# A change to a kernel

A Trainium2 kernel in raw Bass. Each change is traced through the code before it is run; then its result is given, and at the end why.

## The inputs

From the reference program:

~~~python
kernel_name = 'mk_seq_postln_d1_jaxref_r4_b9f589'
~~~

The reference program's inputs, by name, type and shape:

~~~text
L0_attn_x: float32 [4, 1024, 256]
L0_attn_W_in: float32 [1024, 256]
L0_attn_conv_w: float32 [512, 1, 4]
L0_attn_conv_b: float32 [512]
L0_attn_W_x: float32 [33, 512]
L0_attn_W_dt: float32 [512, 1]
L0_attn_b_dt: float32 [512]
L0_attn_A_log: float32 [16]
L0_attn_D: float32 [512]
L0_attn_W_out: float32 [256, 512]
L0_ffn_router_w: float32 [8, 256]
L0_ffn_expert_w1: float32 [8, 1024, 256]
L0_ffn_expert_b1: float32 [8, 1024]
L0_ffn_expert_w2: float32 [8, 256, 1024]
L0_ffn_expert_b2: float32 [8, 256]
~~~

## The kernel

This version passes the check below. Parts that the changes do not touch are left out, as marked.

~~~python
from contextlib import ExitStack
import numpy as np
import concourse.bass as bass
from concourse import mybir
ALU = mybir.AluOpType
ACT = mybir.ActivationFunctionType
AXX = mybir.AxisListType.X
F32 = mybir.dt.float32
I32 = mybir.dt.int32
U32 = mybir.dt.uint32
F32R = mybir.dt.float32r
P = 128
SEQS, SEQ, DIM = 4, 1024, 256
INNER, STATE, TAPS = 512, 16, 4
FF, EXPERTS, TOPK = 1024, 8, 2
TOKENS = SEQS * SEQ
T = 512
BLOCKS = TOKENS // T
HALVES = SEQ // T
KC = DIM // P
EC = INNER // P
TT = T // P
ROW = DIM + 4
REGION = TOKENS + P
SLOTS = TOKENS * TOPK // P + EXPERTS - 1
TRASH = TOKENS * TOPK
EPS = 1e-5
S_RING = 4
P_RING = 3
B_RING = 3
C_RING = 2
C_LAG = 2
DA_RING = 3
PIECES, PW = 16, 256
W_LOADS = 4
W_RING = 3
Y_RING = 4
X_RING = 4
POOL_DBX = [1] * STATE
POOL_HC = [0] * STATE
def hold(eng, held):
    eng.sem_inc(held, 1)
def setup(nc, d, t):
    with ExitStack() as ctx:
        loaded = ctx.enter_context(nc.semaphore("setup_loaded"))
        pool_done = ctx.enter_context(nc.semaphore("setup_pool"))
        exp_done = ctx.enter_context(nc.semaphore("setup_exp"))
        dve_done = ctx.enter_context(nc.semaphore("setup_dve"))
        block = ctx.enter_context(nc.Block())
        loads = [(t.w_in, d.w_in.rearrange("(k p) n -> p k n", p=P)),
                 (t.conv_w, d.conv_w), (t.conv_b, d.conv_b),
                 (t.w_x, d.w_x.rearrange("(c p) n -> p c n", p=P)),
                 (t.w_dt, d.w_dt), (t.dt_col, d.dt_col), (t.b_dt, d.b_dt),
                 (t.neg_a, d.a_log.partition_broadcast(P)),
                 (t.d_col, d.d_skip),
                 (t.w_out, d.w_out.rearrange("(c p) n -> p c n", p=P)),
                 (t.router, d.router.rearrange("(k p) n -> p k n", p=P))]
        @block.sync
        def _(sp):
            for dst, src in loads:
                sp.dma_start(dst[:], src).then_inc(loaded, 16)
        @block.gpsimd
        def _(pool):
            nc.gpsimd.memset(t.ident[:], 0.0).then_inc(pool_done, 1)
            nc.gpsimd.memset(t.before[:], 1.0).then_inc(pool_done, 1)
            nc.gpsimd.memset(t.ones[:], 1.0).then_inc(pool_done, 1)
            nc.gpsimd.memset(t.minus_half[:], -0.5).then_inc(pool_done, 1)
            nc.gpsimd.iota(t.iota_e[:], pattern=[[1, EXPERTS]], base=0, channel_multiplier=0).then_inc(pool_done, 1)
            nc.gpsimd.iota(t.iota_t[:], pattern=[[2 * P, TT]], base=0, channel_multiplier=2).then_inc(pool_done, 1)
            pool.wait_ge(pool_done, 6)
            nc.gpsimd.affine_select(out=t.ident[:], in_=t.ident[:], compare_op=ALU.not_equal, fill=1.0, base=0,
                                    pattern=[[-1, P]], channel_multiplier=1).then_inc(pool_done, 1)
            nc.gpsimd.affine_select(out=t.before[:], in_=t.before[:], compare_op=ALU.is_gt, fill=0.0, base=0,
                                    pattern=[[1, P]], channel_multiplier=-1).then_inc(pool_done, 1)
        @block.scalar
        def _(act):
            act.wait_ge(loaded, 16 * len(loads))
            nc.scalar.activation(t.neg_a[:], t.neg_a[:], ACT.Exp).then_inc(exp_done, 1)
        @block.vector
        def _(dve):
            nc.vector.memset(t.zeros[:], 0.0)
            nc.vector.memset(t.base[:], 0.0)
            dve.wait_ge(pool_done, 8)
            nc.vector.tensor_copy(t.iota_ef[:], t.iota_e[:])
            nc.vector.tensor_copy(t.token2[:], t.iota_t[:])
            dve.wait_ge(exp_done, 1)
            nc.vector.tensor_scalar(t.neg_a[:], t.neg_a[:], -1.0, None, ALU.mult)
            for c in range(EC):
                nc.vector.tensor_scalar(t.diag_d[:, c, :], t.ident[:], t.d_col[:, c:c + 1], None, ALU.mult)
                nc.vector.tensor_scalar(t.w_xdt[:, c, :], t.ones[:], t.dt_col[:, c:c + 1], None, ALU.mult)
            nc.vector.memset(t.xp[:, :, T:T + TAPS - 1], 0.0).then_inc(dve_done, 1)
            dve.wait_ge(dve_done, 1)
def mamba(nc, d, t):
    with ExitStack() as ctx:
        def sb(name, shape, dt=F32):
            return ctx.enter_context(nc.sbuf_tensor(name, shape, dt))
        def ps(name, shape):
            return ctx.enter_context(nc.psum_tensor(name, shape, F32))
        def sem(name):
            return ctx.enter_context(nc.semaphore(name))
        x_t = sb("x_t", [P, 2, KC, T])
        x_tok = sb("x_tok", [P, TT, DIM])
        xc = sb("xc", [P, 2, EC, T])
        dt = sb("dt", [P, 2, EC, T])
        u = sb("u", [P, 2, EC, T])
        ssm = sb("ssm", [2 * STATE, T])
        cut = [0]
        def view(*shape):
            size = int(np.prod(shape))
            at, cut[0] = cut[0], cut[0] + size
            assert cut[0] <= t.arena.shape[1]
            names = "abcd"[:len(shape)]
            return t.arena[:, at:at + size].rearrange(
                f"p ({' '.join(names)}) -> p {' '.join(names)}", **dict(zip(names, shape)))
        scan = view(S_RING, EC, T + 1)
        assert cut[0] >= PIECES * 2 * PW
        prod = view(P_RING, EC, T)
        decay = view(DA_RING, EC, T + 1)
        raw = view(2, PW)
        parts = view(2, 2, PW)
        b_row = view(B_RING, T)
        c_row = view(C_RING, T)
        carry = sb("carry", [P, STATE, EC])
        ys = sb("ys", [P, EC, T])
        xrow = sb("xrow", [P, 2, TT, ROW])
        x1_t = sb("x1_t", [P, TT, KC, P])
        stats = sb("stats", [P, TT, 6])
        mv = sb("mv", [P, TT, 2])
        var = sb("var", [P, 2 * TT])
        rstd = sb("rstd", [P, TT])
        shift = sb("shift", [P, TT])
        logit = sb("logit", [P, TT, EXPERTS])
        ex = sb("ex", [P, TT, EXPERTS])
        mx = sb("mx", [P, TT])
        top = sb("top", [P, TT, 8])
        idx = sb("idx", [P, TT, 8], U32)
        wk = sb("wk", [P, TT, TOPK])
        ek = sb("ek", [P, TT, TOPK])
        onehot = sb("onehot", [P, TT, TOPK, EXPERTS])
        member = sb("member", [P, TT + 1, EXPERTS])
        rank = sb("rank", [P, TT, EXPERTS])
        rk = sb("rk", [P, TT, TOPK])
        pos = sb("pos", [P, 2, TT, TOPK], U32)
        MAX_J = TOKENS // P
        cut[0] = S_RING * EC * (T + 1)
        thresholds_i = view(MAX_J).bitcast(I32)
        slot_i = view(SLOTS).bitcast(I32)
        tail_i = view(EXPERTS).bitcast(I32)
        pad_i = view(1).bitcast(I32)
        thresholds = view(MAX_J)
        over = view(EXPERTS, MAX_J)
        n_slots = view(EXPERTS)
        ends = view(EXPERTS)
        passed = view(SLOTS, EXPERTS)
        slot_start = view(SLOTS)
        slot_valid = view(SLOTS)
        tail_f = view(EXPERTS)
        tail_row = view(ROW)
        assert cut[0] <= (S_RING + P_RING) * EC * T
        y_ps = ps("y_ps", [P, EC, T])
        in_ps = ps("in_ps", [P, 2, T])
        aux_ps = ps("aux_ps", [P, T])
        out_ps = ps("out_ps", [P, 2, DIM])
        xt_loaded = [sem(f"xt_loaded{k}") for k in range(2)]
        xtok_loaded = sem("xtok_loaded")
        inproj_done = sem("inproj_done")
        halo_done = sem("halo_done")
        xp_done = sem("xp_done")
        tap_done = sem("tap_done")
        silu_done = sem("silu_done")
        ssm_ps_done = sem("ssm_ps_done")
        ssm_done = sem("ssm_done")
        bc_stored = sem("bc_stored")
        b_loaded = [sem(f"b_loaded{k}") for k in range(B_RING)]
        c_loaded = [sem(f"c_loaded{k}") for k in range(C_RING)]
        z_done = sem("z_done")
        z_read = sem("z_read")
        ln_done = sem("ln_done")
        dt_done = sem("dt_done")
        u_done = sem("u_done")
        carried_in = sem("carried_in")
        carried_out = sem("carried_out")
        decay_done = sem("decay_done")
        dbx_pool, dbx_dve = sem("dbx_pool"), sem("dbx_dve")
        hc_pool, hc_dve = sem("hc_pool"), sem("hc_dve")
        scan_done = sem("scan_done")
        sum_done = sem("sum_done")
        ys_done = sem("ys_done")
        outproj_done = sem("outproj_done")
        pre_done = sem("pre_done")
        stats_done = sem("stats_done")
        norm_chain = sem("norm_chain")
        rstd_done = sem("rstd_done")
        x1_done = sem("x1_done")
        x1_stored = [sem(f"x1_stored{k}") for k in range(2)]
        turned = sem("turned")
        turned_read = sem("turned_read")
        logit_ps_done = sem("logit_ps_done")
        logit_done = sem("logit_done")
        route = sem("route")
        shifted = sem("shifted")
        place_chain = sem("place_chain")
        ex_done = sem("ex_done")
        member_done = sem("member_done")
        rank_ps_done = sem("rank_ps_done")
        rank_read = sem("rank_read")
        pos_done = sem("pos_done")
        early_sent = [sem(f"early_sent{k}") for k in range(2)]
        late_sent = [sem(f"late_sent{k}") for k in range(2)]
        early_free = sem("early_free")
        late_free = sem("late_free")
        cut_done = sem("cut_done")
        made = sem("made")
        chain = sem("chain")
        tails_known = sem("tails_known")
        tails_stored = sem("tails_stored")
        first_loaded = sem("first_loaded")
        raw_loaded = [sem(f"raw_loaded{k}") for k in range(2)]
        high_done = sem("high_done")
        low_done = sem("low_done")
        parts_stored = [sem(f"parts_stored{k}") for k in range(2)]
        held_sp, held_act, held_dve, held_pool = sem("held_sp"), sem("held_act"), sem("held_dve"), sem("held_pool")
        block = ctx.enter_context(nc.Block())
        n_pd, n_ph = sum(POOL_DBX), sum(POOL_HC)
        def earlier(i, n, k):
            return (i, n - k) if n >= k else (i - 1, n - k + STATE)
        def slot_before(i, n, ring):
            return (i, n - ring) if n >= ring else (i - 1, max(m for m in range(STATE) if m % ring == n))
        def known_past(i):
            return not isinstance(i, int) or i >= 0
        def wait_dbx(eng, i, n):
            if not known_past(i):
                return
            if POOL_DBX[n]:
                eng.wait_ge(dbx_pool, n_pd * i + sum(POOL_DBX[:n + 1]))
            else:
                eng.wait_ge(dbx_dve, (STATE - n_pd) * i + n + 1 - sum(POOL_DBX[:n + 1]))
        def wait_hc(eng, i, n):
            if not known_past(i):
                return
            if POOL_HC[n]:
                eng.wait_ge(hc_pool, n_ph * i + sum(POOL_HC[:n + 1]))
            else:
                eng.wait_ge(hc_dve, (STATE - n_ph) * i + n + 1 - sum(POOL_HC[:n + 1]))
        def wait_past(eng, s, per, i, n):
            if known_past(i):
                eng.wait_ge(s, per * i + n)
        def wait_row(eng, loaded, i, n):
            ring = len(loaded)
            a_block = len(range(n % ring, STATE, ring))
            eng.wait_ge(loaded[n % ring], 16 * a_block * i + 16 * (n // ring + 1))
# ... lines 252 to 263 left out
        def store_tails(eng, experts):
            eng.wait_ge(tails_known, 1)
            for e in experts:
                row = eng.value_load(t.tail_at[0:1, e:e + 1], min_val=0, max_val=EXPERTS * REGION)
                eng.dma_start(d.rows[bass.ds(row, P), :], tail_row[:]).then_inc(tails_stored, 16)
        @block.sync
        def _(sp):
            def step(i, half, scans, front, back, place):
                f, r, fp, rp = i + 1, i - 1, 1 - half, 1 - half
                if front:
                    wait_past(sp, sum_done, STATE, f - 2, KC * EC + 2)
                    hold(sp, held_sp)
                    sp.dma_start(x_t[:, fp], d.x_t[f]).then_inc(xt_loaded[fp], 16)
                if back:
                    wait_past(sp, pre_done, TT, r - 1, TT)
                    hold(sp, held_sp)
                    sp.dma_start(x_tok[:], d.x_tok[r]).then_inc(xtok_loaded, 16)
                def load_b(n):
                    if n == 0:
                        sp.wait_ge(bc_stored, 16 * i + 16)
                        hold(sp, held_sp)
                    wait_dbx(sp, *slot_before(i, n, B_RING))
                    hold(sp, held_sp)
                    sp.dma_start(b_row[:, n % B_RING], d.bc[i, n, :].partition_broadcast(P))\
                        .then_inc(b_loaded[n % B_RING], 16)
                def load_c(i, n):
                    wait_hc(sp, *earlier(i, n, C_RING))
                    hold(sp, held_sp)
                    sp.dma_start(c_row[:, n % C_RING], d.bc[i, STATE + n, :].partition_broadcast(P))\
                        .then_inc(c_loaded[n % C_RING], 16)
                for n in range(STATE):
                    if back and n < C_LAG:
                        load_c(i - 1, n - C_LAG + STATE)
                    if scans:
                        if n >= C_LAG:
                            load_c(i, n - C_LAG)
                        load_b(n)
# ... lines 301 to 351 left out
                def sum_states(n):
                    wait_hc(pe, i, n)
                    if n == 0:
                        wait_past(pe, ys_done, 1, i - 1, 1)
                    for c in range(EC):
                        last = nc.tensor.matmul(y_ps[:, c, :], t.ident[:], prod[:, n % P_RING, c, :],
                                                start=(n == 0), stop=(n == STATE - 1))
                    last.then_inc(sum_done, 1)
# ... lines 360 to 386 left out
                def logits():
                    pe.wait_ge(turned_read, 2 * (i - 2) + 2)
                    for j in range(TT):
                        for k in range(KC):
                            last = nc.tensor.matmul(aux_ps[:, j * EXPERTS:(j + 1) * EXPERTS], x1_t[:, j, k, :],
                                                    t.router[:, k, :], start=(k == 0), stop=(k == KC - 1))
                    last.then_inc(logit_ps_done, 1)
# ... lines 394 to 434 left out
                def halo():
                    wait_past(act, tap_done, (TAPS - 1) * EC, f - 1, (TAPS - 1) * EC)
                    wait_past(act, dt_done, 1, f - 1, 1)
                    src = t.xp[:, :, T:T + TAPS - 1] if fp == 1 else t.zeros[:, :, 0:TAPS - 1]
                    nc.scalar.copy(t.xp[:, :, 0:TAPS - 1], src).then_inc(halo_done, 1)
# ... lines 440 to 448 left out
                def silu():
                    act.wait_ge(tap_done, (TAPS - 1) * EC * (f + 1))
                    nc.scalar.activation(xc[:, fp], xc[:, fp], ACT.Silu).then_inc(silu_done, 1)
                def ssm_out():
                    act.wait_ge(ssm_ps_done, f + 1)
                    wait_past(act, bc_stored, 16, f - 1, 16)
                    nc.scalar.copy(ssm[:], aux_ps[0:2 * STATE, :]).then_inc(ssm_done, 1)
                    act.wait_ge(ssm_done, f + 1)
                    hold(act, held_act)
                    act.dma_start(d.bc[f], ssm[:]).then_inc(bc_stored, 16)
                def normed():
                    act.wait_ge(rstd_done, 2 * (r + 1))
                    for j in range(TT):
                        nc.scalar.activation(xrow[:, 1 - half, j, 0:DIM], xrow[:, 1 - half, j, 0:DIM], ACT.Identity,
                                             bias=shift[:, j:j + 1], scale=rstd[:, j:j + 1]).then_inc(x1_done, 1)
                def store_x1():
                    act.wait_ge(x1_done, TT * r + TT)
                    hold(act, held_act)
                    act.dma_start(d.x1[r], xrow[:, 1 - half, :, 0:DIM]).then_inc(x1_stored[1 - half], 16)
                def z_parts(c):
                    act.wait_ge(z_done, f + 1)
                    if c == 0:
                        wait_past(act, decay_done, STATE, f - 2, STATE)
                    nc.scalar.activation(t.xp[:, c, 0:T], in_ps[:, 0, :], ACT.Abs,
                                         bias=t.b_dt[:, c:c + 1], scale=t.w_dt[:, c:c + 1]).then_inc(z_read, 1)
                    nc.scalar.activation(dt[:, fp, c, :], in_ps[:, 0, :], ACT.Relu,
                                         bias=t.b_dt[:, c:c + 1], scale=t.w_dt[:, c:c + 1]).then_inc(z_read, 1)
                def soft_tail():
                    act.wait_ge(z_read, 2 * EC * (f + 1))
                    nc.scalar.activation(t.xp[:, :, 0:T], t.xp[:, :, 0:T], ACT.Exp, scale=-1.0).then_inc(ln_done, 1)
                    act.wait_ge(ln_done, 2 * f + 1)
                    nc.scalar.activation(t.xp[:, :, 0:T], t.xp[:, :, 0:T], ACT.Ln, bias=t.ones[:, 0:1])\
                        .then_inc(ln_done, 1)
                def carry_in(n):
                    wait_hc(act, *earlier(i, n, S_RING))
                    if par == 1:
                        act.wait_ge(carried_out, STATE * ((i - 1) // 2) + n + 1 if isinstance(i, int)
                                    else 8 * (i - 1) + n + 1)
                    src = carry[:, n, :].unsqueeze(2) if par == 1 else t.zeros[:, :, 0:1]
                    nc.scalar.copy(scan[:, n % S_RING, :, 0:1], src).then_inc(carried_in, 1)
                def carry_out(n):
                    act.wait_ge(scan_done, STATE * i + n + 1)
                    nc.scalar.copy(carry[:, n, :].unsqueeze(2), scan[:, n % S_RING, :, T:T + 1])\
                        .then_inc(carried_out, 1)
                def decays(n):
                    if n == 0:
                        act.wait_ge(dt_done, i + 1)
                    wait_past(act, scan_done, STATE, *[(a, b + 1) for a, b in [slot_before(i, n, DA_RING)]][0])
                    nc.scalar.activation(decay[:, n % DA_RING, :, 1:], dt[:, par], ACT.Exp,
                                         scale=t.neg_a[:, n:n + 1]).then_inc(decay_done, 1)
                def y_silu():
                    act.wait_ge(sum_done, STATE * (r + 1))
                    wait_past(act, outproj_done, 2, r - 1, 2)
                    nc.scalar.activation(ys[:], y_ps[:], ACT.Silu).then_inc(ys_done, 1)
                def turned_out(h):
                    act.wait_ge(turned, 2 * (i - 2) + h + 1)
                    wait_past(act, logit_ps_done, 1, i - 3, 1)
                    nc.scalar.copy(x1_t[:, 2 * h:2 * h + 2].rearrange("p j k q -> p (j k q)"),
                                   in_ps[:, 1, :] if h == 0 else aux_ps[:])\
                        .then_inc(turned_read, 1)
                def router_exp():
                    act.wait_ge(shifted, i - 1)
                    nc.scalar.activation(ex[:], ex[:], ACT.Exp).then_inc(ex_done, 1)
# ... lines 512 to 520 left out
                def high_part(n):
                    act.wait_ge(raw_loaded[n % 2], 8 * PIECES * i + 16 * (n // 2) + 16)
                    if not isinstance(i, int) or PIECES * i + n >= 2:
                        act.wait_ge(parts_stored[n % 2], 8 * PIECES * i + 16 * (n // 2))
                    nc.scalar.copy(parts[:, n % 2, 0].bitcast(F32R), raw[:, n % 2]).then_inc(high_done, 1)
# ... lines 526 to 581 left out
        LINKS = 11
        PLACE_LINKS = 6
        @block.vector
        def _(dve):
            def step(i, half, scans, front, back, place):
# ... lines 587 to 594 left out
                    nc.vector.scalar_tensor_tensor(out=xc[:, fp, c, :], in0=src, scalar=t.conv_w[:, c, col:col + 1],
                                                   in1=xc[:, fp, c, :], op0=ALU.mult, op1=ALU.add)\
                        .then_inc(tap_done, 1)
                def step_sizes():
                    dve.wait_ge(ln_done, 2 * f + 2)
                    nc.vector.tensor_tensor(dt[:, fp], dt[:, fp], t.xp[:, :, 0:T], ALU.add).then_inc(dt_done, 1)
                    dve.wait_ge(dt_done, f + 1)
                    wait_dbx(dve, f - 2, STATE - 1)
                    nc.vector.tensor_tensor(u[:, fp], dt[:, fp], xc[:, fp], ALU.mult).then_inc(u_done, 1)
                def dbx(n):
                    wait_row(dve, b_loaded, i, n)
                    dve.wait_ge(carried_in, STATE * i + n + 1)
                    dve.wait_ge(u_done, i + 1)
                    nc.vector.tensor_tensor(scan[:, n % S_RING, :, 1:], u[:, par],
                                            b_row[:, n % B_RING:n % B_RING + 1, :].broadcast_to([P, EC, T]), ALU.mult)\
                        .then_inc(dbx_dve, 1)
                def hc(n):
                    wait_row(dve, c_loaded, i, n)
                    dve.wait_ge(scan_done, STATE * i + n + 1)
                    wait_past(dve, sum_done, STATE, *[(a, b + 1) for a, b in [slot_before(i, n, P_RING)]][0])
                    nc.vector.tensor_tensor(prod[:, n % P_RING], scan[:, n % S_RING, :, 1:],
                                            c_row[:, n % C_RING:n % C_RING + 1, :].broadcast_to([P, EC, T]), ALU.mult)\
                        .then_inc(hc_dve, 1)
                def recurrence(n):
                    dve.wait_ge(decay_done, STATE * i + n + 1)
                    dve.wait_ge(carried_in, STATE * i + n + 1)
                    wait_dbx(dve, i, n)
                    line = scan[:, n % S_RING].rearrange("p c t -> p (c t)")
                    nc.vector.tensor_tensor_scan(line, decay[:, n % DA_RING].rearrange("p c t -> p (c t)"), line,
                                                 0.0, ALU.mult, ALU.add).then_inc(scan_done, 1)
                def residual(j):
                    dve.wait_ge(outproj_done, 2 * r + j // 2 + 1)
                    if j == 0:
                        dve.wait_ge(xtok_loaded, 16 * (r + 1))
                        dve.wait_ge(x1_stored[rp], 8 * (r - rp) + 16)
                        dve.wait_ge(early_free, r + 1)
                    if j == 2:
                        dve.wait_ge(late_free, r + 1)
                    nc.vector.tensor_tensor(xrow[:, rp, j, 0:DIM], out_ps[:, j % 2, :], x_tok[:, j, :], ALU.add)\
                        .then_inc(pre_done, 1)
                def moments(j):
                    dve.wait_ge(pre_done, TT * r + j + 1)
                    nc.vector.bn_stats(stats[:, j, :], xrow[:, rp, j, 0:DIM]).then_inc(stats_done, 1)
                def variance():
                    dve.wait_ge(stats_done, TT * (r + 1))
                    wait_past(dve, x1_done, TT, r - 1, TT)
                    hold(dve, held_dve)
                    for j in range(TT):
                        last = nc.vector.bn_aggr(mv[:, j, :], stats[:, j, :])
                    last.then_inc(norm_chain, 1)
                    dve.wait_ge(norm_chain, 2 * r + 1)
                    nc.vector.tensor_scalar(var[:, TT:], mv[:, :, 0], -1.0, None, ALU.mult)
                    nc.vector.tensor_scalar(var[:, 0:TT], mv[:, :, 1], EPS, None, ALU.add).then_inc(norm_chain, 1)
                links, placed = [0], [0]
                def link(ins):
                    links[0] += 1
                    ins.then_inc(route, 1)
                    dve.wait_ge(route, LINKS * (i - 2) + links[0])
                def place_link(ins):
                    placed[0] += 1
                    ins.then_inc(place_chain, 1)
                    dve.wait_ge(place_chain, PLACE_LINKS * (i - 2) + placed[0])
                def router_shift():
                    dve.wait_ge(logit_ps_done, i - 1)
                    nc.vector.tensor_copy(logit[:].rearrange("p j e -> p (j e)"),
                                          aux_ps[:, 0:TT * EXPERTS]).then_inc(logit_done, 1)
                    dve.wait_ge(logit_done, i - 1)
                    link(nc.vector.tensor_reduce(mx[:], logit[:], AXX, ALU.max))
                    nc.vector.tensor_tensor(ex[:], logit[:], mx[:].unsqueeze(2).broadcast_to([P, TT, EXPERTS]),
                                            ALU.subtract).then_inc(shifted, 1)
                def router_top():
                    dve.wait_ge(ex_done, i - 1)
                    link(nc.vector.tensor_reduce(mx[:], ex[:], AXX, ALU.add))
                    link(nc.vector.reciprocal(mx[:], mx[:]))
                    link(nc.vector.tensor_tensor(ex[:], ex[:], mx[:].unsqueeze(2).broadcast_to([P, TT, EXPERTS]),
                                                 ALU.mult))
                    hold(dve, held_dve)
                    for j in range(TT):
                        last = nc.vector.max(top[:, j, :], ex[:, j, :])
                    link(last)
                    hold(dve, held_dve)
                    for j in range(TT):
                        last = nc.vector.max_index(idx[:, j, :], top[:, j, :], ex[:, j, :])
                    link(last)
                    link(nc.vector.scalar_tensor_tensor(out=mx[:], in0=top[:, :, 0], scalar=1e-9, in1=top[:, :, 1],
                                                        op0=ALU.add, op1=ALU.add))
                    link(nc.vector.reciprocal(mx[:], mx[:]))
                    link(nc.vector.tensor_tensor(wk[:], top[:, :, 0:TOPK],
                                                 mx[:].unsqueeze(2).broadcast_to([P, TT, TOPK]), ALU.mult))
                    link(nc.vector.tensor_copy(ek[:], idx[:, :, 0:TOPK]))
                    link(nc.vector.tensor_tensor(
                        onehot[:].rearrange("p j k e -> p (j k) e"),
                        t.iota_ef[:].unsqueeze(1).broadcast_to([P, TT * TOPK, EXPERTS]),
                        ek[:].rearrange("p j k -> p (j k)").unsqueeze(2).broadcast_to([P, TT * TOPK, EXPERTS]),
                        ALU.is_equal))
                    nc.vector.tensor_tensor(member[:, 0:TT], onehot[:, :, 0, :], onehot[:, :, 1, :], ALU.add)\
                        .then_inc(member_done, 1)
                    assert links[0] == LINKS, links
                def router_place():
                    dve.wait_ge(rank_ps_done, i - 1)
                    place_link(nc.vector.tensor_tensor(rank[:], out_ps[:, 0, 0:TT * EXPERTS].rearrange("p (j e) -> p j e",
                                                                                                e=EXPERTS),
                                                 t.base[:].unsqueeze(1).broadcast_to([P, TT, EXPERTS]), ALU.add))
                    nc.vector.tensor_tensor(t.base[:], t.base[:], out_ps[:, 0, TT * EXPERTS:(TT + 1) * EXPERTS],
                                            ALU.add).then_inc(rank_read, 1)
                    for k in range(TOPK):
                        place_link(nc.vector.tensor_tensor(onehot[:, :, k, :], onehot[:, :, k, :], rank[:], ALU.mult))
                    place_link(nc.vector.tensor_reduce(rk[:], onehot[:], AXX, ALU.add))
                    place_link(nc.vector.scalar_tensor_tensor(out=rk[:], in0=ek[:], scalar=float(REGION), in1=rk[:],
                                                        op0=ALU.mult, op1=ALU.add))
                    nc.vector.tensor_copy(pos[:, par], rk[:])
                    nc.vector.tensor_copy(xrow[:, par, :, DIM:DIM + 2], wk[:, :, 0:1].broadcast_to([P, TT, 2]))
                    nc.vector.tensor_copy(xrow[:, par, :, DIM + 2], wk[:, :, 1])
                    dve.wait_ge(rank_read, i - 1)
                    place_link(nc.vector.tensor_copy(xrow[:, par, :, DIM + 3], t.token2[:]))
                    nc.vector.tensor_copy(xrow[:, par, :, DIM + 1], ek[:, :, 0])
                    nc.vector.tensor_scalar(t.token2[:], t.token2[:], float(TOPK * T), None, ALU.add)\
                        .then_inc(pos_done, 1)
                    dve.wait_ge(pos_done, i - 1)
                    assert placed[0] == PLACE_LINKS, placed
                for n in range(STATE):
                    if scans:
                        if not POOL_DBX[n]:
                            dbx(n)
                        recurrence(n)
                        if n >= 1 and not POOL_HC[n - 1]:
                            hc(n - 1)
                    if place and n == 3:
                        router_shift()
                    if front:
                        if 4 <= n <= 7:
                            for k in range(1, TAPS):
                                tap(n - 4, k)
                    if back and (n == 5 or n == 9):
                        for j in range(2) if n == 5 else range(2, TT):
                            residual(j)
                        for j in range(2) if n == 5 else range(2, TT):
                            moments(j)
                    if place and n == 8:
                        router_top()
                    if back:
                        if n == 10:
                            variance()
                    if place and n == 13:
                        router_place()
                    if front and n == 14:
                        step_sizes()
                if scans and not POOL_HC[STATE - 1]:
                    hc(STATE - 1)
            def tables():
                links = [0]
                def link(ins):
                    links[0] += 1
                    ins.then_inc(chain, 1)
                    dve.wait_ge(chain, links[0])
                dve.wait_ge(made, 4)
                dve.wait_ge(sum_done, STATE * BLOCKS)
                link(nc.vector.tensor_copy(tail_f[:], tail_i[:]))
                link(nc.vector.memset(tail_row[:], 0.0))
                link(nc.vector.memset(tail_row[:, DIM + 1:DIM + 2], -1.0))
                link(nc.vector.tensor_copy(tail_row[:, DIM + 3:DIM + 4], pad_i[:]))
                link(nc.vector.tensor_tensor(tail_f[:], tail_f[:], t.base[:], ALU.add))
                nc.vector.tensor_copy(t.tail_at[:], tail_f[:]).then_inc(tails_known, 1)
                link(nc.vector.tensor_copy(thresholds[:], thresholds_i[:]))
                link(nc.vector.tensor_copy(t.slot_f[:], slot_i[:]))
                link(nc.vector.tensor_tensor(over[:], t.base[:].unsqueeze(2).broadcast_to([P, EXPERTS, MAX_J]),
                                             thresholds[:].unsqueeze(1).broadcast_to([P, EXPERTS, MAX_J]), ALU.is_gt))
                link(nc.vector.tensor_reduce(n_slots[:], over[:], AXX, ALU.add))
                link(nc.vector.tensor_tensor_scan(ends[:], t.ones[:, 0:EXPERTS], n_slots[:], 0.0, ALU.mult, ALU.add))
                link(nc.vector.tensor_tensor(passed[:], t.slot_f[:].unsqueeze(2).broadcast_to([P, SLOTS, EXPERTS]),
                                             ends[:].unsqueeze(1).broadcast_to([P, SLOTS, EXPERTS]), ALU.is_ge))
                link(nc.vector.tensor_reduce(t.slot_e[:], passed[:], AXX, ALU.add))
                link(nc.vector.tensor_tensor(passed[:], passed[:],
                                             n_slots[:].unsqueeze(1).broadcast_to([P, SLOTS, EXPERTS]), ALU.mult))
                link(nc.vector.tensor_reduce(slot_start[:], passed[:], AXX, ALU.add))
                link(nc.vector.tensor_scalar(slot_valid[:], t.slot_e[:], float(EXPERTS), None, ALU.is_lt))
                link(nc.vector.tensor_tensor(slot_start[:], t.slot_f[:], slot_start[:], ALU.subtract))
                link(nc.vector.tensor_scalar(slot_start[:], slot_start[:], float(P), None, ALU.mult))
                link(nc.vector.scalar_tensor_tensor(out=slot_start[:], in0=t.slot_e[:], scalar=float(REGION),
                                                    in1=slot_start[:], op0=ALU.mult, op1=ALU.add))
                link(nc.vector.tensor_tensor(slot_start[:], slot_start[:], slot_valid[:], ALU.mult))
                link(nc.vector.tensor_scalar(t.slot_e[:], t.slot_e[:], float(EXPERTS - 1), None, ALU.min))
                link(nc.vector.tensor_scalar(slot_valid[:], slot_valid[:], -float(EXPERTS * REGION),
                                             float(EXPERTS * REGION), ALU.mult, ALU.add))
                link(nc.vector.tensor_tensor(slot_start[:], slot_start[:], slot_valid[:], ALU.add))
                link(nc.vector.tensor_scalar(t.slot_f[:], t.slot_f[:], float(P), None, ALU.mult))
                link(nc.vector.tensor_copy(t.slot_ei[:], t.slot_e[:]))
                link(nc.vector.tensor_scalar(t.ends_i[:], ends[:], 1.0, None, ALU.add))
                link(nc.vector.tensor_copy(t.slot_row[:], slot_start[:]))
            nc.vector.memset(member[:, TT, :], 0.0)
            for k in range(DA_RING):
                nc.vector.memset(decay[:, k, :, 0:1], 0.0).then_inc(cut_done, 1)
            dve.wait_ge(cut_done, DA_RING)
            steps(dve, step)
            tables()
        @block.gpsimd
        def _(pool):
            def step(i, half, scans, front, back, place):
                f, r, par, rp = i + 1, i - 1, half, 1 - half
                def dbx(n):
                    if n == 0:
                        pool.wait_ge(u_done, i + 1)
                    wait_row(pool, b_loaded, i, n)
                    pool.wait_ge(carried_in, STATE * i + n + 1)
                    nc.gpsimd.tensor_tensor(scan[:, n % S_RING, :, 1:], u[:, par],
                                            b_row[:, n % B_RING:n % B_RING + 1, :].broadcast_to([P, EC, T]), ALU.mult)\
                        .then_inc(dbx_pool, 1)
                def hc(n):
                    wait_row(pool, c_loaded, i, n)
                    pool.wait_ge(scan_done, STATE * i + n + 1)
                    wait_past(pool, sum_done, STATE, *[(a, b + 1) for a, b in [slot_before(i, n, P_RING)]][0])
                    nc.gpsimd.tensor_tensor(prod[:, n % P_RING], scan[:, n % S_RING, :, 1:],
                                            c_row[:, n % C_RING:n % C_RING + 1, :].broadcast_to([P, EC, T]), ALU.mult)\
                        .then_inc(hc_pool, 1)
                def rstds():
                    pool.wait_ge(norm_chain, 2 * r + 2)
                    nc.gpsimd.tensor_tensor(rstd[:], var[:, 0:TT], t.minus_half[:], ALU.pow).then_inc(rstd_done, 1)
                    pool.wait_ge(rstd_done, 2 * r + 1)
                    nc.gpsimd.tensor_tensor(shift[:], var[:, TT:], rstd[:], ALU.mult).then_inc(rstd_done, 1)
                def low_part(a, n):
                    pool.wait_ge(high_done, PIECES * a + n + 1)
                    nc.gpsimd.tensor_tensor(parts[:, n % 2, 1].bitcast(F32R), raw[:, n % 2], parts[:, n % 2, 0],
                                            ALU.subtract).then_inc(low_done, 1)
                def send_rows(b, k, j):
                    if j == 0:
                        pool.wait_ge(pos_done, b + 1)
                        pool.wait_ge(x1_done, TT * (b + 1))
                        hold(pool, held_pool)
                    for c in range(TOPK):
                        pool.indirect_dma_start(
                            out=d.rows, out_offset=bass.IndirectOffsetOnAxis(ap=pos[:, k, j, c:c + 1], axis=0),
                            in_=xrow[:, k, j, :], in_offset=None)\
                            .then_inc((early_sent if j < TT // 2 else late_sent)[k], 16)
                def sent(sems, free):
                    pool.wait_ge(sems[rp], 4 * TT * TOPK * (i - 3 - rp) + 8 * TT * TOPK)
                    pool.sem_inc(free, 1)
                if isinstance(i, int) and i == BLOCKS + 1:
                    pool.wait_ge(sum_done, STATE * BLOCKS)
                    for out, pattern, base, channel in ((thresholds_i, [[P, MAX_J]], 0, 0), (slot_i, [[1, SLOTS]], 0, 0),
                                                        (tail_i, [[REGION, EXPERTS]], 0, 0), (pad_i, [[0, 1]], TRASH - 1, 1)):
                        nc.gpsimd.iota(out, pattern=pattern, base=base, channel_multiplier=channel).then_inc(made, 1)
                for n in range(STATE):
                    if scans:
                        if POOL_DBX[n]:
                            dbx(n)
                        if n >= 1 and POOL_HC[n - 1]:
                            hc(n - 1)
                    if (scans and n >= 1) or (n == 0 and back):
                        low_part(*earlier(i, n, 1))
                    if not isinstance(i, int) or i >= 3:
                        if n == 2:
                            sent(early_sent, early_free)
                        if n == 5:
                            send_rows(i - 3, rp, 2)
                        if n == 6:
                            send_rows(i - 3, rp, 3)
                        if n == 7:
                            sent(late_sent, late_free)
                    if back and n == 12:
                        rstds()
                    if place and n >= 14:
                        send_rows(i - 2, par, n - 14)
                if scans and POOL_HC[STATE - 1]:
                    hc(STATE - 1)
            pool.sem_inc(early_free, 2)
            pool.sem_inc(late_free, 2)
            steps(pool, step)
            for j in range(2, TT):
                for c in range(TOPK):
                    pool.indirect_dma_start(
                        out=d.rows, out_offset=bass.IndirectOffsetOnAxis(ap=pos[:, 1, j, c:c + 1], axis=0),
                        in_=xrow[:, 1, j, :], in_offset=None).then_inc(late_sent[1], 16)
            for k in range(2):
                pool.wait_ge(early_sent[k], 8 * TT * TOPK * BLOCKS // 2)
                pool.wait_ge(late_sent[k], 8 * TT * TOPK * BLOCKS // 2)
def experts(nc, d, t):
    with ExitStack() as ctx:
        def sb(name, shape, dt=F32):
            return ctx.enter_context(nc.sbuf_tensor(name, shape, dt))
        def ps(name, shape):
            return ctx.enter_context(nc.psum_tensor(name, shape, F32))
        def sem(name):
            return ctx.enter_context(nc.semaphore(name))
        b1 = sb("b1", [P, EXPERTS, FF])
        b2 = sb("b2", [P, EXPERTS, DIM])
        FC = FF // P
        tags = sb("tags", [P, Y_RING, 6])
        dest = sb("dest", [P, Y_RING], U32)
        xg = sb("xg", [P, X_RING, ROW])
        xg_t = sb("xg_t", [P, 2, 2, KC, P], F32R)
        h = sb("h", [P, FF])
        h_t = sb("h_t", [P, FC, P])
        h_parts = sb("h_parts", [P, 2, FC, P], F32R)
        y = sb("y", [P, Y_RING, DIM])
        xt_ps = ps("xt_ps", [P, T])
        h_ps = ps("h_ps", [P, 2, T])
        ht_ps = ps("ht_ps", [P, FC, P])
        y_ps2 = ps("y_ps2", [P, 2, T])
        w_r = t.w.bitcast(F32R)
        w_loaded = [sem(f"w_loaded{e}") for e in range(EXPERTS)]
        w_ready = sem("w_ready")
        x_loaded = [sem(f"x_loaded{k}") for k in range(X_RING)]
        xt_done = sem("xt_done")
        x_high = sem("x_high")
        x_low = sem("x_low")
        h_ps_done = sem("h_ps_done")
        h_done = sem("h_done")
        ht_ps_done = sem("ht_ps_done")
        gelu_done = sem("gelu_done")
        h_high = sem("h_high")
        h_low = sem("h_low")
        y_ps_done = sem("y_ps_done")
        y_biased = sem("y_biased")
        y_done = sem("y_done")
        tag_chain = sem("tag_chain")
        y_sent = [sem(f"y_sent{k}") for k in range(Y_RING)]
        y_free = sem("y_free")
        x1_loaded = sem("x1_loaded")
        held_sp, held_pool = sem("held_sp2"), sem("held_pool2")
        block = ctx.enter_context(nc.Block())
        HALF = FF // 2
        PRODUCTS = ((0, 0), (0, 1), (1, 0))
        def wait_x(eng, s, k):
            eng.wait_ge(x_loaded[k], (16 // X_RING) * (s - k) + 16)
        @block.sync
        def _(sp):
            def load_expert(e):
                sp.dma_start(b1[:, e], d.b1[e].partition_broadcast(P)).then_inc(w_loaded[e], 16)
                sp.dma_start(b2[:, e], d.b2[e].partition_broadcast(P)).then_inc(w_loaded[e], 16)
                loads = W_LOADS if e > 0 else 0
                for m in range(loads):
                    lo, hi = m * PIECES // W_LOADS, (m + 1) * PIECES // W_LOADS
                    sp.wait_ge(w_loaded[e], 16 * (m + 2))
                    sp.dma_start(t.w[:, e % W_RING, lo:hi].rearrange("p q h n -> p q (h n)"),
                                 d.parts[e, lo:hi].rearrange("q p h n -> p q (h n)")).then_inc(w_loaded[e], 16)
                sp.wait_ge(w_loaded[e], 16 * (loads + 2))
                sp.sem_inc(w_ready, 1)
            load_expert(0)
            for k in range(X_RING):
                sp.wait_ge(x_loaded[k], 16)
            for e in range(1, W_RING):
                load_expert(e)
            for b in range(BLOCKS):
                sp.dma_start(t.x1[:, b], d.x1[b]).then_inc(x1_loaded, 16)
                sp.wait_ge(x1_loaded, 16 * (b + 1))
            for e in range(W_RING, EXPERTS):
                end = sp.value_load(t.ends_i[0:1, e - W_RING:e - W_RING + 1], min_val=1, max_val=SLOTS + 1)
                sp.wait_ge(y_ps_done, end)
                hold(sp, held_sp)
                load_expert(e)
        @block.gpsimd
        def _(pool):
            pool.sem_inc(y_free, Y_RING)
            def load_x(s, k):
                if not isinstance(s, int) or s >= X_RING:
                    pool.wait_ge(xt_done, s - (X_RING - 1))
                    pool.wait_ge(tag_chain, 4 * (s - X_RING) + 4)
                    hold(pool, held_pool)
                row = pool.value_load(t.slot_row[0:1, bass.ds(s, 1)], min_val=0, max_val=EXPERTS * REGION)
                pool.dma_start(xg[:, k], d.rows[bass.ds(row, P), :]).then_inc(x_loaded[k], 16)
            for s in range(X_RING):
                load_x(s, s)
            def send(s, k):
                if not isinstance(s, int) or s >= Y_RING:
                    pool.wait_ge(y_sent[k], (16 // Y_RING) * (s - k))
                    pool.sem_inc(y_free, 1)
                pool.wait_ge(y_done, s + 1)
                hold(pool, held_pool)
                pool.indirect_dma_start(out=d.y, out_offset=bass.IndirectOffsetOnAxis(ap=dest[:, k:k + 1], axis=0),
                                        in_=y[:, k, :], in_offset=None).then_inc(y_sent[k], 16)
            for s in range(X_RING):
                send(s, s % Y_RING)
                load_x(s + X_RING, s)
            with nc.Fori(1, SLOTS // X_RING - 1, engines=(pool.engine,), hint_back_edge=True) as q:
                for m in range(X_RING):
                    send(X_RING * q + m, m % Y_RING)
                    load_x(X_RING * q + (m + X_RING), m)
            for s in range(X_RING * (SLOTS // X_RING - 1), SLOTS):
                send(s, s % Y_RING)
                if s + X_RING < SLOTS:
                    load_x(s + X_RING, s % X_RING)
            for k in range(Y_RING):
                pool.wait_ge(y_sent[k], 16 * len(range(k, SLOTS, Y_RING)))
        @block.scalar
        def _(act):
            def read_xt(s, k):
                act.wait_ge(xt_done, s + 1)
                if not isinstance(s, int) or s >= 2:
                    act.wait_ge(h_ps_done, 2 * (s - 1))
                nc.scalar.copy(xg_t[:, k, 0].rearrange("p k q -> p (k q)"), xt_ps[:, 0:KC * P]).then_inc(x_high, 1)
            def gelu(s):
                for g in range(2):
                    act.wait_ge(ht_ps_done, 2 * s + g + 1)
                    if g == 0 and (not isinstance(s, int) or s >= 1):
                        act.wait_ge(y_ps_done, s + 1)
                    lo, hi = g * FC // 2, (g + 1) * FC // 2
                    nc.scalar.activation(h_t[:, lo:hi, :], ht_ps[:, lo:hi, :], ACT.Gelu).then_inc(gelu_done, 1)
                    act.wait_ge(gelu_done, 2 * s + g + 1)
                    nc.scalar.copy(h_parts[:, 0, lo:hi, :], h_t[:, lo:hi, :]).then_inc(h_high, 1)
            read_xt(0, 0)
            read_xt(1, 1)
# ... lines 996 to 1008 left out
            def turn_x(s, k):
                wait_x(pe, s, k)
                if not isinstance(s, int) or s >= 1:
                    pe.wait_ge(x_low, s)
                for c in range(KC):
                    last = nc.tensor.transpose(xt_ps[:, c * P:(c + 1) * P], xg[:, k, c * P:(c + 1) * P], t.ident[:])
                last.then_inc(xt_done, 1)
            def expert_of(s):
                return pe.value_load(t.slot_ei[0:1, bass.ds(s, 1)], min_val=0, max_val=EXPERTS - 1)
# ... lines 1018 to 1035 left out
            def turn_h(s):
                for g in range(2):
                    pe.wait_ge(h_done, 2 * s + g + 1)
                    if not isinstance(s, int) or s >= 1:
                        pe.wait_ge(gelu_done, 2 * s - 1 + g)
                    for j in range(g * FC // 2, (g + 1) * FC // 2):
                        last = nc.tensor.transpose(ht_ps[:, j, :], h[:, j * P:(j + 1) * P], t.ident[:])
                    last.then_inc(ht_ps_done, 1)
# ... lines 1044 to 1099 left out
            def expert_of(s):
                return dve.value_load(t.slot_ei[0:1, bass.ds(s, 1)], min_val=0, max_val=EXPERTS - 1)
            def bias_h(s, e):
                for g in range(2):
                    dve.wait_ge(h_ps_done, 2 * s + g + 1)
                    if not isinstance(s, int) or s >= 1:
                        dve.wait_ge(ht_ps_done, 2 * s - 1 + g)
                    nc.vector.tensor_tensor(h[:, g * HALF:(g + 1) * HALF], h_ps[:, g, :],
                                            b1[:, bass.ds(e, 1), g * HALF:(g + 1) * HALF].squeeze(1),
                                            ALU.add).then_inc(h_done, 1)
            def x_rest(s, k):
                dve.wait_ge(x_high, s + 1)
                nc.vector.tensor_tensor(xg_t[:, k, 1].rearrange("p k q -> p (k q)"), xt_ps[:, 0:KC * P],
                                        xg_t[:, k, 0].rearrange("p k q -> p (k q)").bitcast(F32), ALU.subtract)\
                    .then_inc(x_low, 1)
            def h_rest(s):
                for g in range(2):
                    dve.wait_ge(h_high, 2 * s + g + 1)
                    lo, hi = g * FC // 2, (g + 1) * FC // 2
                    nc.vector.tensor_tensor(h_parts[:, 1, lo:hi, :], h_t[:, lo:hi, :],
                                            h_parts[:, 0, lo:hi, :].bitcast(F32), ALU.subtract).then_inc(h_low, 1)
            def bias_y(s, k, e):
                dve.wait_ge(y_ps_done, s + 2)
                nc.vector.tensor_tensor(y[:, k, :], y_ps2[:, k % 2, 0:DIM], b2[:, bass.ds(e, 1), :].squeeze(1),
                                        ALU.add).then_inc(y_biased, 1)
                dve.wait_ge(y_biased, s + 2)
                dve.wait_ge(tag_chain, 4 * s + 4)
                nc.vector.tensor_scalar(y[:, k, :], y[:, k, :], tags[:, k, 3:4], None, ALU.mult)\
                    .then_inc(y_done, 1)
# ... lines 1129 to 1150 left out
def combine(nc, d, t):
    with ExitStack() as ctx:
        G = 2
        N = TOKENS // P // G
        B = 8
        ye = ctx.enter_context(nc.sbuf_tensor("c_y", [P, B, G, TOPK, DIM], F32))
        o = ctx.enter_context(nc.sbuf_tensor("c_o", [P, B, G, DIM], F32))
        stats = ctx.enter_context(nc.sbuf_tensor("c_stats", [P, G, 6], F32))
        mv = ctx.enter_context(nc.sbuf_tensor("c_mv", [P, G, 2], F32))
        var = ctx.enter_context(nc.sbuf_tensor("c_var", [P, B, 2, G], F32))
        rstd = ctx.enter_context(nc.sbuf_tensor("c_rstd", [P, B, 2, G], F32))
        sem = lambda name: ctx.enter_context(nc.semaphore(name))
# ... lines 1163 to 1172 left out
        def _(sp):
            for m in range(N):
                if m >= B:
                    sp.wait_ge(added, m - B + 1)
                sp.dma_start(ye[:, m % B], y_v[:, G * m:G * m + G]).then_inc(loaded[m % B], 16)
        @block.gpsimd
        def _(pool):
            def add(m):
                pool.wait_ge(loaded[m % B], 16 * (m // B + 1))
                if m >= B:
                    pool.wait_ge(stored[m % B], 16 * (m // B))
                nc.gpsimd.tensor_tensor(o[:, m % B], ye[:, m % B, :, 0, :], ye[:, m % B, :, 1, :], ALU.add)\
                    .then_inc(added, 1)
            def rstds(m):
                b = m % B
                pool.wait_ge(chain, 5 * m + 5)
                nc.gpsimd.tensor_tensor(rstd[:, b, 0], var[:, b, 0], t.minus_half[:, 0:G], ALU.pow)\
                    .then_inc(rstd_done, 1)
                pool.wait_ge(rstd_done, 2 * m + 1)
                nc.gpsimd.tensor_tensor(rstd[:, b, 1], var[:, b, 1], rstd[:, b, 0], ALU.mult)\
                    .then_inc(rstd_done, 1)
# ... lines 1194 to 1204 left out
                def link(ins):
                    links[0] += 1
                    ins.then_inc(chain, 1)
                    dve.wait_ge(chain, links[0])
# ... lines 1209 to 1235 left out
def build(nc, d):
    assert EXPERTS == BLOCKS and PIECES == STATE and PW == DIM
    d.bc = nc.dram_tensor("bc_rows", [BLOCKS, 2 * STATE, T], F32, kind="Internal").ap()
    d.parts = nc.dram_tensor("weight_parts", [EXPERTS, PIECES, P, 2, PW], F32, kind="Internal").ap()
    d.x1 = nc.dram_tensor("x1_rows", [BLOCKS, P, TT, DIM], F32, kind="Internal").ap()
    d.rows = nc.dram_tensor("expert_rows", [EXPERTS * REGION + P, ROW], F32, kind="Internal").ap()
    d.y = nc.dram_tensor("expert_out", [TRASH + SLOTS * P, DIM], F32, kind="Internal").ap()
    t = Names()
    with ExitStack() as ctx:
        def sb(name, shape, dt=F32):
            return ctx.enter_context(nc.sbuf_tensor(name, shape, dt))
        t.ident = sb("ident", [P, P])
        t.before = sb("before", [P, P])
# ... lines 1249 to 1265 left out
        with ExitStack() as phase:
            def sb(name, shape, dt=F32):
                return phase.enter_context(nc.sbuf_tensor(name, shape, dt))
# ... lines 1269 to 1285 left out
        t.x1 = ctx.enter_context(nc.sbuf_tensor("x1", [P, BLOCKS, TT, DIM], F32))
        experts(nc, d, t)
        combine(nc, d, t)
def kernel(L0_attn_x, L0_attn_W_in, L0_attn_conv_w, L0_attn_conv_b, L0_attn_W_x, L0_attn_W_dt, L0_attn_b_dt,
# ... lines 1290 to 1293 left out
    def lay(a):
        return np.ascontiguousarray(a)
    def columns(a):
        return lay(a.reshape(EC, P, -1).transpose(1, 0, 2))
# ... lines 1298 to 1323 left out
    d.x_t = nc.dram_tensor("in_x_t", arrays["in_x_t"].shape, F32, kind="ExternalInput").ap()
    d.x_tok = nc.dram_tensor("in_x_tok", arrays["in_x_tok"].shape, F32, kind="ExternalInput").ap()
    d.w_in = nc.dram_tensor("in_w_in", arrays["in_w_in"].shape, F32, kind="ExternalInput").ap()
    d.conv_w = nc.dram_tensor("in_conv_w", arrays["in_conv_w"].shape, F32, kind="ExternalInput").ap()
    d.conv_b = nc.dram_tensor("in_conv_b", arrays["in_conv_b"].shape, F32, kind="ExternalInput").ap()
    d.w_x = nc.dram_tensor("in_w_x", arrays["in_w_x"].shape, F32, kind="ExternalInput").ap()
    d.w_dt = nc.dram_tensor("in_w_dt", arrays["in_w_dt"].shape, F32, kind="ExternalInput").ap()
    d.dt_col = nc.dram_tensor("in_dt_col", arrays["in_dt_col"].shape, F32, kind="ExternalInput").ap()
    d.b_dt = nc.dram_tensor("in_b_dt", arrays["in_b_dt"].shape, F32, kind="ExternalInput").ap()
    d.a_log = nc.dram_tensor("in_a_log", arrays["in_a_log"].shape, F32, kind="ExternalInput").ap()
    d.d_skip = nc.dram_tensor("in_d_skip", arrays["in_d_skip"].shape, F32, kind="ExternalInput").ap()
    d.w_out = nc.dram_tensor("in_w_out", arrays["in_w_out"].shape, F32, kind="ExternalInput").ap()
    d.router = nc.dram_tensor("in_router", arrays["in_router"].shape, F32, kind="ExternalInput").ap()
    d.pieces = nc.dram_tensor("in_pieces", arrays["in_pieces"].shape, F32, kind="ExternalInput").ap()
    d.b1 = nc.dram_tensor("in_b1", arrays["in_b1"].shape, F32, kind="ExternalInput").ap()
    d.b2 = nc.dram_tensor("in_b2", arrays["in_b2"].shape, F32, kind="ExternalInput").ap()
    d.out = nc.dram_tensor("out_0", (TOKENS, DIM), F32, kind="ExternalOutput").ap()
# ... lines 1341 to 1344 left out
~~~

## The check

Each version is built for the chip and then run in the instruction-level simulator with its race detector on. The run must end, and the outputs must be finite and agree with the reference within bounds. A version can fail by a data race, a semaphore race, a deadlock, NaN or inf, wrong values, a read of memory that it has not written, or a refusal by the build. The simulator fills memory that was never written with NaN and refuses most reads of bytes that still belong to an earlier tile.

## Change 1, to the kernel above

~~~diff
--- before.py
+++ after.py
@@ -36,7 +36,7 @@
 W_RING = 3
 Y_RING = 4
 X_RING = 4
-POOL_DBX = [1] * STATE
+POOL_DBX = [0] + [1] * (STATE - 1)
 POOL_HC = [0] * STATE
 def hold(eng, held):
     eng.sem_inc(held, 1)
~~~

### Trace

1. Single hunk: `POOL_DBX` goes from sixteen ones to `[0] + [1]*15`. It moves state 0's dbx from GpSimd to VectorE. It touches `scan` slot 0, `u`, `b_row` slot 0, the semaphores `dbx_pool` and `dbx_dve`, and every count derived from `n_pd` (16 becomes 15).

2. Counts first. `wait_dbx` for n=0 now waits `dbx_dve >= (16-15)*i + 0 + 1 - 0 = i+1`. DVE increments `dbx_dve` once per block, so block 0 gives 1 and block 7 gives 8. For n≥1 the wait is `dbx_pool >= 15*i + n`. Pool issues n=1..15, so block 0 ends at 15, block 3 at 60 and block 7 at 120. Both agree.

3. Slot reuse. `load_b(3)` waits on `slot_before(i,3,3) = (i,0)`, now `dbx_dve >= i+1`, which is the true reader of slot 0. `load_b(0)` of block i waits on `(i-1,15)`, Pool 15*(i-1)+15. Overwriting `u` in `step_sizes` waits `wait_dbx(dve, f - 2, STATE - 1)`, the last Pool reader; the DVE reader, `dbx(0)`, has been waited for by DVE's own `recurrence(0)` through `wait_dbx(dve, i, 0)`. These close.

4. Can DVE's new `dbx(0)` deadlock? It waits for `b_loaded[0]`, `carried_in >= 16i+1` and `u_done >= i+1`. It follows hc(15) of block i-1, which needs C row 15. SP loads that row at n=1, after `load_b(0)`, and that load waits only for `bc_stored` and Pool's dbx 15. `carry_in(0)` waits for hc(i-1,12), earlier on DVE. Nothing printed makes these wait on `dbx(0)`. No cycle is seen.

5. Operand legality: `scan`, `u` and `b_row` are SBUF fp32, and `hc` already uses the same form on DVE with a broadcast row. `recurrence(0)` follows with `wait_dbx(dve, i, 0)`, meeting the same-engine semaphore need that the Trainium skill states for VectorE.

6. What happens to waits tied to state 0 on Pool? Pool's dbx holds `if n == 0: pool.wait_ge(u_done, i + 1)`. Pool's loop calls `dbx(n)` only `if POOL_DBX[n]`, so n=0 is never called and this wait disappears for every block. Pool's `dbx(1)` still reads `u[:, par]`. Its remaining waits are `wait_row(pool, b_loaded, i, 1)` and `carried_in >= 16i+2`. Does either imply u is written?

7. Block 0. `u[:, 0]` is written by DVE in step -1 at n=14: `dt` add with `dt_done`, then `u_done`. Pool `dbx(1)` waits `b_loaded[1] >= 16`. SP issues that load after `bc_stored >= 16`; its `wait_dbx` on block -1 is skipped. `bc_stored` comes from ACT's `ssm_out`, which depends on the projection, not on dt or u. No link from `u_done` there.

8. `carried_in >= 2` comes from ACT's `carry_in(0)` and `carry_in(1)`. For i=0 `wait_hc` returns at once and par is 0, so zeros are copied. Neighbouring `decays(0)` waits `dt_done >= 1`, which is incremented before the u multiply; its `scan_done` wait is for block -1 and is skipped. `halo` likewise waits only `tap_done` and `dt_done`. The exact ACT order in `step` is left out. `carry_out(0)` would wait for `scan_done >= 1`, hence u, but only an order placing it ahead of `carry_in(1)` would help, and the printed lines do not show one.

9. Other Pool work ahead of `dbx(1)`: at step 0 there is no back half, so no `low_part` at n=0, and the sends need i≥3. Nothing earlier on Pool waits on `u_done`. The engines run independently, so Pool may read `u[:, 0]` while DVE is still writing its 2048 elements per partition.

10. Middle block, i=3: `decays(0)` waits `slot_before(3,0,3) = (2,15)`, `scan_done >= 48`, issued on DVE after u of block 3. If ACT issues `decays(0)` before `carry_in(1)`, block 3 is ordered indirectly. The same would hold for block 7. This leaves block 0 as the exposed place, without rescuing it.

11. Ranking: counts, slots and progress hold. The vanished `u_done` wait leaves Pool's block 0 `dbx(1)` read of `u` unordered with DVE's write on the printed lines. An early read could also meet unwritten bytes, but likelier the unordered access pair is met first. The forecast is a data race, subject only to the unseen ACT order.

Verdict before the run: it fails with a data race (chance of passing: 10 in 100).

### Result

The version failed with a data race.

~~~text
RaceCondition: Single-core race (core 0)
READ(u) without proper synchronization with prior op WRITE(u) which is DVE instruction #32, but this READ is only synchronized with DVE instructions through #31.
Prior Instruction I-4510 : DVE TensorTensor wait:S[dt_done]>=1 out=[dt.float32@u_set:[[4096, 128], [1, 2048]]] in=[dt.float32@dt_set:[[4096, 128], [1, 2048]], dt.float32@xc_set:[[4096, 128], [1, 2048]]] op=AluOpType.mult  update:S[u_done]++1
Current Instruction I-6444 :  PL TensorTensor wait:S[carried_in]>=2 out=[dt.float32@arena_set+2053:[[24604, 128], [513, 4], [1, 512]]] in=[dt.float32@u_set:[[4096, 128], [1, 2048]], dt.float32@arena_set+22556:[[24604, 128], [0, 4], [1, 512]]] op=AluOpType.mult  update:S[dbx_pool]++1
~~~

## Trying a fix

Steps 6 and 7 found it. I-6444 is Pool's dbx(1) of block 0, released by carried_in>=2; its read of u meets the DVE multiply I-4510, whose u_done increment Pool no longer awaits. The guard must sit on the first state that Pool takes.

~~~diff
--- before.py
+++ after.py
@@ -793,5 +793,5 @@
                 f, r, par, rp = i + 1, i - 1, half, 1 - half
                 def dbx(n):
-                    if n == 0:
+                    if n == POOL_DBX.index(1):
                         pool.wait_ge(u_done, i + 1)
                     wait_row(pool, b_loaded, i, n)
~~~

`POOL_DBX.index(1)` is 1, so Pool waits for `u_done >= i + 1` before its first read of `u` in each block; later states follow in queue order. The count is one increment per block, and the increment comes a step earlier on DVE, so no cycle arises. DVE's `dbx(0)` already has its own wait. What remains is a second race hidden by the first, for instance around `scan` slot 0 or `dbx_dve`, where some waits are left out of the print. Chance of passing: 82 in 100.

The patched version passed the check.

The pass confirms that the returned `u_done` wait cures the race and adds no deadlock or further race in the simulator; the patched version was not run on a chip. It adds no needless order and gives up nothing: VectorE keeps `dbx(0)`. "The guard must sit on the first state that Pool takes" is too strong: an unconditional wait, as in VectorE's `dbx`, would also serve.

## Why change 1 failed

Engines synchronise only through semaphores, and unsynced access to the same memory is a real hazard, as the Trainium skill's architecture page says. A wait on VectorE therefore orders nothing on GpSimd by itself; GpSimd must itself wait for something that comes after the write. Before the change, `POOL_DBX[0]` was 1, so `dbx(0)` carried the wait and queue order covered the later states. A chip would be exposed too; no chip run is shown.

The trace in hindsight. Step 6 decided it, and steps 7 to 9 followed block 0 and found no printed link. Step 9's "the sends need i≥3" is true only of the sends at `n` = 5 and 6; those under `if place and n >= 14` send block `i - 2` and have no such bound. They come after `dbx(1)` in the step, so the conclusion stands. The recounts hold: `dbx_pool` ends at 15, 60 and 120 after blocks 0, 3 and 7, and `scan_done >= 48` at i=3 follows the write of that block's `u`. Steps 8 and 10 rested on ACT's unprinted issue order, and steps 7 and 9 on the unprinted `steps`. The result settles the ACT doubt for block 0: no order there covers `u`. Whether later blocks are ordered through `decays(0)` is not run separately. The patched version supports the closing of counts and progress in steps 2 to 4 in the simulator.

To carry over. When a table moves one iteration's work to another engine, look for waits guarded by that iteration's index inside the function the old engine still uses. Check that the first iteration left on that engine is still ordered after the writes of shared operands such as `u`, by its own wait or through another that it keeps.
